# Rescheduling of the last sequence's attention, LoRA, WKV and gating stages beside the previous sequence's experts

A Trainium2 kernel in raw Bass, reviewed for correctness before it was run.

## The reference

~~~python
import numpy as np
import jax
import jax.numpy as jnp
def _softmax(x, axis=-1):
    return jax.nn.softmax(x, axis=axis)
def _gelu(x):
    return jax.nn.gelu(x, approximate=True)
def _silu(x):
    return jax.nn.silu(x)
def _sigmoid(x):
    return jax.nn.sigmoid(x)
def _layernorm(x, axis=-1, eps=1e-05):
    m = jnp.mean(x, axis=axis, keepdims=True)
    v = jnp.var(x, axis=axis, keepdims=True)
    return (x - m) / jnp.sqrt(v + eps)
def _scatter_add(tgt, idx, src, axis=0):
    return tgt.at[idx].add(src)
def _segment_sum(src, seg, n):
    return jax.ops.segment_sum(src, seg, n)
kernel_name = 'mk_sandwich_d2_jaxref_r8_a08c00'
def setup_inputs(seed: int=0):
    np.random.seed(seed)
    _w = jnp.asarray
    def _L0_attn_setup():
        import jax, jax.numpy as jnp
        import numpy as np
        D_MODEL = 128
        N_HEADS = 16
        D_HEAD = D_MODEL // N_HEADS
        M_SLOPE = 0.5
        BATCH = 2
        SEQ = 256
        def _alibi_bias(n_heads, seq_len, m, dtype):
            slopes = m ** jnp.arange(n_heads, dtype=dtype)
            pos = jnp.arange(seq_len, dtype=dtype)
            dist = jnp.abs(pos[:, None] - pos[None, :])
            return -dist[None, :, :] * slopes[:, None, None]
        key = jax.random.key(seed)
        k1, k2, k3 = jax.random.split(key, 3)
        x = jax.random.normal(k1, (BATCH, SEQ, D_MODEL), dtype=jnp.float32)
        qkv_w = jax.random.normal(k2, (3 * D_MODEL, D_MODEL), dtype=jnp.float32) * (1.0 / np.sqrt(D_MODEL))
        qkv_b = jnp.zeros((3 * D_MODEL,), dtype=jnp.float32)
        out_w = jax.random.normal(k3, (D_MODEL, D_MODEL), dtype=jnp.float32) * (1.0 / np.sqrt(D_MODEL))
        out_b = jnp.zeros((D_MODEL,), dtype=jnp.float32)
        return {'x': x, 'qkv_w': qkv_w, 'qkv_b': qkv_b, 'out_w': out_w, 'out_b': out_b}
    _L0_attn_in = _L0_attn_setup()
    def _L0_ffn_setup():
        import jax, jax.numpy as jnp
        import numpy as np
        B, S, IN, OUT, E, R = (8, 512, 128, 128, 8, 8)
        LORA_ALPHA = 16
        SCALING = LORA_ALPHA / R
        key = jax.random.key(seed)
        k = jax.random.split(key, 6)
        x = jax.random.normal(k[0], (B, S, IN), dtype=jnp.float32)
        base_w = jax.random.normal(k[1], (OUT, IN), dtype=jnp.float32) * 0.02
        base_b = jnp.zeros((OUT,), dtype=jnp.float32)
        lora_A = jax.random.normal(k[2], (IN, R), dtype=jnp.float32) * 0.02
        lora_B = jax.random.normal(k[3], (E, R, OUT), dtype=jnp.float32) * 0.02
        router_w = jax.random.normal(k[4], (E, IN), dtype=jnp.float32) * 0.02
        router_b = jnp.zeros((E,), dtype=jnp.float32)
        return {'x': x, 'base_w': base_w, 'base_b': base_b, 'lora_A': lora_A, 'lora_B': lora_B, 'router_w': router_w, 'router_b': router_b}
    _L0_ffn_in = _L0_ffn_setup()
    def _L1_attn_setup():
        import jax, jax.numpy as jnp
        from jax import lax
        import numpy as np
        B, T, C = (8, 256, 128)
        ATT_SCALE = 1.0
        LN_EPS = 1e-05
        def _layernorm(x, g, b):
            mu = jnp.mean(x, axis=-1, keepdims=True)
            var = jnp.mean(jnp.square(x - mu), axis=-1, keepdims=True)
            return (x - mu) * lax.rsqrt(var + LN_EPS) * g + b
        def _wkv_scan(k, v, td):
            kT = jnp.swapaxes(k, 0, 1)
            vT = jnp.swapaxes(v, 0, 1)
            def step(carry, kv):
                num, den = carry
                kt, vt = kv
                den = den * td + kt
                num = num * td + kt * vt
                return ((num, den), num / (den + 1e-08))
            z = jnp.zeros((k.shape[0], k.shape[2]), dtype=k.dtype)
            _, wkvT = lax.scan(step, (z, z), (kT, vT))
            return jnp.swapaxes(wkvT, 0, 1)
        def _reference_tuple_inner(x, time_decay, time_mix_k, time_mix_v, time_mix_r, Wk, Wv, Wr, Wo, ln_g, ln_b):
            x = _layernorm(x, ln_g, ln_b)
            last_x = jnp.pad(x[:, :-1], ((0, 0), (1, 0), (0, 0)))
            k = (x * time_mix_k + last_x * (1.0 - time_mix_k)) @ Wk.T
            v = (x * time_mix_v + last_x * (1.0 - time_mix_v)) @ Wv.T
            r = (x * time_mix_r + last_x * (1.0 - time_mix_r)) @ Wr.T
            k = k * ATT_SCALE
            td = jnp.exp(time_decay)
            wkv = _wkv_scan(jnp.exp(k), v, td)
            out = jax.nn.sigmoid(r) * wkv @ Wo.T
            new_state = x[:, -1:]
            return (out, new_state)
        key = jax.random.key(seed)
        ks = jax.random.split(key, 10)
        scale = 1.0 / np.sqrt(C)
        x = jax.random.normal(ks[0], (B, T, C), dtype=jnp.float32)
        Wk = jax.random.normal(ks[1], (C, C), dtype=jnp.float32) * scale
        Wv = jax.random.normal(ks[2], (C, C), dtype=jnp.float32) * scale
        Wr = jax.random.normal(ks[3], (C, C), dtype=jnp.float32) * scale
        Wo = jax.random.normal(ks[4], (C, C), dtype=jnp.float32) * scale
        decay_init = jnp.linspace(0.1, 0.45, C, dtype=jnp.float32)
        time_decay = jnp.log(decay_init / (1.0 - decay_init))
        time_mix_k = jax.random.uniform(ks[5], (1, 1, C), dtype=jnp.float32) * 0.375
        time_mix_v = jax.random.uniform(ks[6], (1, 1, C), dtype=jnp.float32) * 0.5
        time_mix_r = jax.random.uniform(ks[7], (1, 1, C), dtype=jnp.float32) * 0.375
        ln_g = jnp.ones((C,), dtype=jnp.float32)
        ln_b = jnp.zeros((C,), dtype=jnp.float32)
        return {'x': x, 'time_decay': time_decay, 'time_mix_k': time_mix_k, 'time_mix_v': time_mix_v, 'time_mix_r': time_mix_r, 'Wk': Wk, 'Wv': Wv, 'Wr': Wr, 'Wo': Wo, 'ln_g': ln_g, 'ln_b': ln_b}
    _L1_attn_in = _L1_attn_setup()
    def _L1_ffn_setup():
        import jax, jax.numpy as jnp
        import numpy as np
        B, S, D, E, K = (2, 256, 128, 8, 2)
        H = 4 * D
        key = jax.random.key(seed)
        ks = jax.random.split(key, 6)
        x = jax.random.normal(ks[0], (B, S, D), dtype=jnp.float32)
        lim_g = np.sqrt(6.0 / (D + E)).astype(np.float32)
        W_gate = jax.random.uniform(ks[1], (D, E), minval=-lim_g, maxval=lim_g, dtype=jnp.float32)
        lim1 = np.sqrt(1.0 / D).astype(np.float32)
        lim2 = np.sqrt(1.0 / H).astype(np.float32)
        W1 = jax.random.uniform(ks[2], (E, D, H), minval=-lim1, maxval=lim1, dtype=jnp.float32)
        b1 = jax.random.uniform(ks[3], (E, H), minval=-lim1, maxval=lim1, dtype=jnp.float32)
        W2 = jax.random.uniform(ks[4], (E, H, D), minval=-lim2, maxval=lim2, dtype=jnp.float32)
        b2 = jax.random.uniform(ks[5], (E, D), minval=-lim2, maxval=lim2, dtype=jnp.float32)
        return {'x': x, 'W_gate': W_gate, 'W1': W1, 'b1': b1, 'W2': W2, 'b2': b2}
    _L1_ffn_in = _L1_ffn_setup()
    _d = {'L0_attn_x': _L0_attn_in['x'], 'L0_attn_qkv_w': _L0_attn_in['qkv_w'], 'L0_attn_qkv_b': _L0_attn_in['qkv_b'], 'L0_attn_out_w': _L0_attn_in['out_w'], 'L0_attn_out_b': _L0_attn_in['out_b'], 'L0_ffn_base_w': _L0_ffn_in['base_w'], 'L0_ffn_base_b': _L0_ffn_in['base_b'], 'L0_ffn_lora_A': _L0_ffn_in['lora_A'], 'L0_ffn_lora_B': _L0_ffn_in['lora_B'], 'L0_ffn_router_w': _L0_ffn_in['router_w'], 'L0_ffn_router_b': _L0_ffn_in['router_b'], 'L1_attn_time_decay': _L1_attn_in['time_decay'], 'L1_attn_time_mix_k': _L1_attn_in['time_mix_k'], 'L1_attn_time_mix_v': _L1_attn_in['time_mix_v'], 'L1_attn_time_mix_r': _L1_attn_in['time_mix_r'], 'L1_attn_Wk': _L1_attn_in['Wk'], 'L1_attn_Wv': _L1_attn_in['Wv'], 'L1_attn_Wr': _L1_attn_in['Wr'], 'L1_attn_Wo': _L1_attn_in['Wo'], 'L1_attn_ln_g': _L1_attn_in['ln_g'], 'L1_attn_ln_b': _L1_attn_in['ln_b'], 'L1_ffn_W_gate': _L1_ffn_in['W_gate'], 'L1_ffn_W1': _L1_ffn_in['W1'], 'L1_ffn_b1': _L1_ffn_in['b1'], 'L1_ffn_W2': _L1_ffn_in['W2'], 'L1_ffn_b2': _L1_ffn_in['b2']}
    _x0 = _d['L0_attn_x']
    _d['L0_attn_x'] = jax.random.normal(jax.random.fold_in(jax.random.key(seed), 1), (8, 512, 128), dtype=_x0.dtype)
    del _x0
    return _d
def reference(L0_attn_x, L0_attn_qkv_w, L0_attn_qkv_b, L0_attn_out_w, L0_attn_out_b, L0_ffn_base_w, L0_ffn_base_b, L0_ffn_lora_A, L0_ffn_lora_B, L0_ffn_router_w, L0_ffn_router_b, L1_attn_time_decay, L1_attn_time_mix_k, L1_attn_time_mix_v, L1_attn_time_mix_r, L1_attn_Wk, L1_attn_Wv, L1_attn_Wr, L1_attn_Wo, L1_attn_ln_g, L1_attn_ln_b, L1_ffn_W_gate, L1_ffn_W1, L1_ffn_b1, L1_ffn_W2, L1_ffn_b2):
    def _L0_attn_ref(x, qkv_w, qkv_b, out_w, out_b):
        import jax, jax.numpy as jnp
        import numpy as np
        D_MODEL = 128
        N_HEADS = 16
        D_HEAD = D_MODEL // N_HEADS
        M_SLOPE = 0.5
        BATCH = 2
        SEQ = 256
        def _alibi_bias(n_heads, seq_len, m, dtype):
            slopes = m ** jnp.arange(n_heads, dtype=dtype)
            pos = jnp.arange(seq_len, dtype=dtype)
            dist = jnp.abs(pos[:, None] - pos[None, :])
            return -dist[None, :, :] * slopes[:, None, None]
        batch, seq_len, d_model = x.shape
        qkv = x @ qkv_w.T + qkv_b
        qkv = qkv.reshape(batch, seq_len, N_HEADS, 3 * D_HEAD).transpose(0, 2, 1, 3)
        q, k, v = jnp.split(qkv, 3, axis=-1)
        scale = jnp.sqrt(jnp.asarray(D_HEAD, dtype=x.dtype))
        scores = jnp.einsum('bhid,bhjd->bhij', q, k) / scale
        scores = scores + _alibi_bias(N_HEADS, seq_len, M_SLOPE, x.dtype)[None]
        attn = jax.nn.softmax(scores, axis=-1)
        out = jnp.einsum('bhij,bhjd->bhid', attn, v)
        out = out.transpose(0, 2, 1, 3).reshape(batch, seq_len, d_model)
        return out @ out_w.T + out_b
    def _L0_ffn_ref(x, base_w, base_b, lora_A, lora_B, router_w, router_b):
        import jax, jax.numpy as jnp
        import numpy as np
        B, S, IN, OUT, E, R = (8, 512, 128, 128, 8, 8)
        LORA_ALPHA = 16
        SCALING = LORA_ALPHA / R
        result = jnp.einsum('bsd,od->bso', x, base_w) + base_b
        logits = jnp.einsum('bsd,ed->bse', x, router_w) + router_b
        gating = jax.nn.softmax(logits, axis=-1).astype(jnp.bfloat16)
        mid = jnp.einsum('bsd,dr->bsr', x, lora_A)
        lora_out = jnp.einsum('bsr,erd,bse->bsd', mid, lora_B, gating.astype(jnp.float32))
        return result + lora_out * SCALING
    def _L1_attn_ref(x, time_decay, time_mix_k, time_mix_v, time_mix_r, Wk, Wv, Wr, Wo, ln_g, ln_b):
        import jax, jax.numpy as jnp
        from jax import lax
        import numpy as np
        B, T, C = (8, 256, 128)
        ATT_SCALE = 1.0
        LN_EPS = 1e-05
        def _layernorm(x, g, b):
            mu = jnp.mean(x, axis=-1, keepdims=True)
            var = jnp.mean(jnp.square(x - mu), axis=-1, keepdims=True)
            return (x - mu) * lax.rsqrt(var + LN_EPS) * g + b
        def _wkv_scan(k, v, td):
            kT = jnp.swapaxes(k, 0, 1)
            vT = jnp.swapaxes(v, 0, 1)
            def step(carry, kv):
                num, den = carry
                kt, vt = kv
                den = den * td + kt
                num = num * td + kt * vt
                return ((num, den), num / (den + 1e-08))
            z = jnp.zeros((k.shape[0], k.shape[2]), dtype=k.dtype)
            _, wkvT = lax.scan(step, (z, z), (kT, vT))
            return jnp.swapaxes(wkvT, 0, 1)
        def _reference_tuple_inner(x, time_decay, time_mix_k, time_mix_v, time_mix_r, Wk, Wv, Wr, Wo, ln_g, ln_b):
            x = _layernorm(x, ln_g, ln_b)
            last_x = jnp.pad(x[:, :-1], ((0, 0), (1, 0), (0, 0)))
            k = (x * time_mix_k + last_x * (1.0 - time_mix_k)) @ Wk.T
            v = (x * time_mix_v + last_x * (1.0 - time_mix_v)) @ Wv.T
            r = (x * time_mix_r + last_x * (1.0 - time_mix_r)) @ Wr.T
            k = k * ATT_SCALE
            td = jnp.exp(time_decay)
            wkv = _wkv_scan(jnp.exp(k), v, td)
            out = jax.nn.sigmoid(r) * wkv @ Wo.T
            new_state = x[:, -1:]
            return (out, new_state)
        return _reference_tuple_inner(x, time_decay, time_mix_k, time_mix_v, time_mix_r, Wk, Wv, Wr, Wo, ln_g, ln_b)[0]
    def _L1_ffn_ref(x, W_gate, W1, b1, W2, b2):
        import jax, jax.numpy as jnp
        import numpy as np
        B, S, D, E, K = (2, 256, 128, 8, 2)
        H = 4 * D
        gate = jnp.einsum('bsd,de->bse', x, W_gate)
        kth = jax.lax.top_k(gate, K)[0][..., -1:]
        mask = jax.nn.softmax(jnp.where(gate >= kth, gate, -jnp.inf), axis=-1)
        h = jax.nn.relu(jnp.einsum('bsd,edh->bseh', x, W1) + b1)
        y = jnp.einsum('bseh,ehd->bsed', h, W2) + b2
        return (y * mask[..., None]).mean(axis=-2)
    x = L0_attn_x
    x = x + _layernorm(_L0_attn_ref(_layernorm(x, axis=-1), L0_attn_qkv_w, L0_attn_qkv_b, L0_attn_out_w, L0_attn_out_b), axis=-1)
    x = x + _layernorm(_L0_ffn_ref(_layernorm(x, axis=-1), L0_ffn_base_w, L0_ffn_base_b, L0_ffn_lora_A, L0_ffn_lora_B, L0_ffn_router_w, L0_ffn_router_b), axis=-1)
    x = x + _layernorm(_L1_attn_ref(_layernorm(x, axis=-1), L1_attn_time_decay, L1_attn_time_mix_k, L1_attn_time_mix_v, L1_attn_time_mix_r, L1_attn_Wk, L1_attn_Wv, L1_attn_Wr, L1_attn_Wo, L1_attn_ln_g, L1_attn_ln_b), axis=-1)
    x = x + _layernorm(_L1_ffn_ref(_layernorm(x, axis=-1), L1_ffn_W_gate, L1_ffn_W1, L1_ffn_b1, L1_ffn_W2, L1_ffn_b2), axis=-1)
    return x
_drawn_inputs = setup_inputs
def setup_inputs(seed=0):
    import zlib
    import numpy as np
    out = dict(_drawn_inputs(seed))
    spreads = {'L0_attn_qkv_b': (0.0, 0.1),
     'L0_attn_out_b': (0.0, 0.1),
     'L0_ffn_base_b': (0.0, 0.1),
     'L0_ffn_router_b': (0.0, 0.73),
     'L1_attn_ln_g': (1.0, 0.2),
     'L1_attn_ln_b': (0.0, 0.1)}
    factors = {'L0_ffn_router_w': 3.288}
    for name, (base, spread) in spreads.items():
        noise = np.random.default_rng([zlib.crc32(name.encode()), seed]).standard_normal(out[name].shape)
        drawn = base * np.exp(spread * noise) if base else spread * noise
        out[name] = jnp.asarray(drawn.astype(out[name].dtype))
    for name, factor in factors.items():
        out[name] = (out[name] * factor).astype(out[name].dtype)
    return out
~~~

## The kernel before

This version passed the check below.

Parts that the change does not touch are left out, as marked.

~~~python
from contextlib import ExitStack
import numpy as np
import concourse.bass as bass
from concourse import mybir
F32 = mybir.dt.float32
BF16 = mybir.dt.bfloat16
ALU = mybir.AluOpType
ACT = mybir.ActivationFunctionType
AX = mybir.AxisListType
P = 128
BATCH, SEQ, D = 8, 512, 128
NT = SEQ // P
HEADS, DH = 16, 8
HG = 4
GROUPS = HEADS // HG
EXPERTS, HID = 8, 512
HB = HID // P
RANK, LORA_E = 8, 8
LORA_SCALE = 16.0 / RANK
EPS = 1e-5
WKV_EPS = 1e-8
SLOTS = [(0, 0), (0, 1), (1, 0), (1, 1), (0, 2), (2, 0)]
BIAS_ROW = DH * len(SLOTS)
MAX_ROW = BIAS_ROW + 3 * NT
CONST_ROWS = 3 * NT + 2
UNITS = HEADS * NT
STEPS = GROUPS * NT
BANK_MAX = (0, 1)
BANK_EXP = (2, 3)
BANK_OUT = 4
BANK_A, BANK_B, BANK_C = 5, 6, 7
EARLY_STEPS = 2
FILL = """lora_mm lora_stats lora_norm_out - lora_res - - wkv_norm - wkv_t
    wkv_mix1 wkv_k wkv_v wkv_den wkv_num wkv_gate wkv_inv - - wkv_out
    wkv_stats wkv_res moe_norm moe_t moe_gate moe_top moe_exp moe_share""".split()
LORA = "lora_t lora_route lora_logits lora_exp lora_outer lora_outer_t".split()
FINISH = ["moe_sum_t", "moe_sum_stats", "moe_res"]
UNITS_E = EXPERTS * HB
BESIDE = {2: (("head_norm3", "i"),), 3: (("heads_t", "i"),), 4: (("attn_mm", "i"),), 5: (("attn_stats", "i"),),
          7: (("attn_res", "i"),), 9: (("lora_norm", "i"),),
          **{11 + 2 * k: ((f, "i"),) for k, f in enumerate(LORA)}}
PREPARE = {12: ("pre_stats",), 15: ("pre_norm",), 19: ("pre_t",), 20: ("qk_mm",), 21: ("qk_scale",),
           22: ("v_mm", "qk_hi"), 24: ("qk_mid",), 26: ("store_parts",)}
ROWS_AT = {0: (0,), **{HB * e - 3: (e,) for e in range(1, EXPERTS)}}
LAST_FROM = 10
FIRST_MAX = 7
MAX_IN_STEP = (1, 1, 4, 4, 4, 4, 4, 4, 3, 3)
UNITS_BEFORE = UNITS - sum(MAX_IN_STEP)
FIRST_GROUP_AT = 22
def timeline(q, i, n):
    seq = {"q": q, "i": i, "n": n}
    yield "loads", i, n
    started = UNITS_E - LAST_FROM - len(LORA) if i is None else 0
    slots = iter([[(f if k >= started else "-", q, None)] + [(p, n, None) for p in PREPARE.get(k, ())] for k, f in enumerate(FILL)])
    for s in range(EARLY_STEPS, STEPS):
        for h4 in range(HG):
            yield "score", i, (s, h4)
            if h4 % 2:
                yield from next(slots)
            if h4 == 1 and s % NT == 1 and s > NT:
                yield "head_t", i, s // NT - 1
        yield from step_end(i, s)
    yield "share_t", q, None
    yield "weigh", i, STEPS - 1
    yield "stacks", n, None
    yield "head_out", i, GROUPS - 1
    yield "v_bias", n, None
    u = 0
    for k in range(UNITS_E):
        yield "expert", q, k
        if k == 1:
            yield "head_t", i, GROUPS - 1
        if n is not None or k < LAST_FROM:
            for name, who in BESIDE.get(k, ()):
                yield name, seq[who], None
        else:
            yield (LORA + FILL)[k - LAST_FROM], i, None
        if k >= FIRST_MAX:
            left = UNITS_BEFORE - u
            for _ in range(min(left, 2 if left > UNITS_E - k else 1)):
                yield "score_max", n, u
                u += 1
            if k == FIRST_GROUP_AT:
                yield "max_t", n, 0
    yield "expert_sum", q, None
    finish = iter([(f, q, None) for f in FINISH])
    for s in range(EARLY_STEPS):
        for h4 in range(HG):
            yield "score", n, (s, h4)
            if h4 % 2 and (f := next(finish, None)):
                yield f
        yield from step_end(n, s)
def step_end(i, s):
    if s > 0:
        yield "weigh", i, s - 1
    if s % NT == 0 and s > 0:
        yield "head_out", i, s // NT - 1
    if s % NT == 1 and s > NT:
        yield "head_norm", i, s // NT - 1
    if s % NT == 2 and s // NT + 1 < GROUPS:
        yield "max_t", i, s // NT + 1
def max_units(s, h4):
    if s >= len(MAX_IN_STEP) or h4 >= MAX_IN_STEP[s]:
        return ()
    return (UNITS_BEFORE + sum(MAX_IN_STEP[:s]) + h4,)
def opening():
    for name in ("first_load", "pre_stats", "pre_norm", "pre_t", "qk_mm", "qk_scale", "v_mm", "qk_hi", "v_bias", "qk_mid",
                 "store_parts", "stacks"):
        yield name, 0, None
    for u in range(UNITS_BEFORE):
        yield "score_max", 0, u
        if u + 1 == HG * NT + 4:
            yield "max_t", 0, 0
    for s in range(EARLY_STEPS):
        for h4 in range(HG):
            yield "score", 0, (s, h4)
        yield from step_end(0, s)
    yield "tables", 0, None
def row_bank(b):
    return BANK_MAX[0] if isinstance(b, int) and b >= BATCH - 2 else BANK_C
def run_pieces(order, pieces):
    for name, seq, arg in order:
        if seq is not None and name in pieces:
            pieces[name](seq, arg) if arg is not None else pieces[name](seq)
def rounds(eng, pieces):
    run_pieces(opening(), pieces)
    run_pieces(timeline(None, 0, 1), pieces)
    with eng.Fori(0, BATCH - 2) as q:
        run_pieces(timeline(q, q + 1, q + 2), pieces)
    run_pieces(timeline(BATCH - 2, BATCH - 1, None), pieces)
    run_pieces(timeline(BATCH - 1, None, None), pieces)
def at(b, k, of):
    return b * of + k
def layer_norms_attention_lora_wkv_moe_kernel(nc, t):
    ctx = ExitStack()
    with ctx:
        def sb(name, shape, dt=F32):
            return ctx.enter_context(nc.sbuf_tensor(name, shape, dt))
        def sem(name):
            return ctx.enter_context(nc.semaphore(name))
        ps = ctx.enter_context(nc.psum_tensor("ps", [P, 8, SEQ], F32))
        def bank4(n, w=D):
            return ps[:, n, 0:NT * w].rearrange("p (t w) -> p t w", t=NT)
        ident = sb("ident", [P, P])
        identb = sb("identb", [P, P], BF16)
# ... lines 146 to 155 left out
        wkk, wkv_, wkr, wko = (sb(n, [P, D]) for n in ("wkk", "wkv_", "wkr", "wko"))
        w_gate = sb("w_gate", [P, EXPERTS])
        w1 = sb("w1", [P, EXPERTS, HID])
        w2 = sb("w2", [P, EXPERTS * HB, D])
        b1 = sb("b1", [P, EXPERTS * HB])
# ... lines 161 to 176 left out
        LN = ("a", "ao", "b", "bo", "c", "co", "d", "do")
# ... lines 178 to 181 left out
        normed = {n: sb(f"normed_{n}", [P, NT, D]) for n in LN}
        h_t = {n: sb(f"h_t_{n}", [P, SEQ]) for n in ("a", "b", "d")}
        qk = [sb(f"qk{i}", [P, SEQ]) for i in range(2)]
        qk_rest = [sb(f"qk_rest{i}", [P, SEQ]) for i in range(2)]
# ... lines 186 to 192 left out
        probs = sb("probs", [P, 2, HG, SEQ])
        heads_t = sb("heads_t", [P, SEQ])
        inv_sum = sb("inv_sum", [P, NT, HG])
        heads = sb("heads", [P, NT, HEADS, DH])
# ... lines 197 to 209 left out
        rstd2 = sb("rstd2", [P, NT])
        rstd12 = sb("rstd12", [P, NT])
        xs_t = sb("xs_t", [P, 1 + SEQ])
        delta = sb("delta", [P, SEQ])
        mixed = [sb(f"mixed{i}", [P, SEQ]) for i in range(3)]
        exp_k = sb("exp_k", [P, SEQ])
        exp_r = sb("exp_r", [P, SEQ])
        kv = sb("kv", [P, SEQ])
        den = sb("den", [P, SEQ])
        num = sb("num", [P, SEQ])
        den_eps = sb("den_eps", [P, SEQ])
        wkv = sb("wkv", [P, SEQ])
        gates = sb("gates", [P, NT, EXPERTS])
        top = sb("top", [P, NT, 8])
        chosen = sb("chosen", [P, NT, EXPERTS])
        gate_sh = sb("gate_sh", [P, NT, EXPERTS])
        gate_exp = sb("gate_exp", [P, NT, EXPERTS])
        gate_kept = sb("gate_kept", [P, NT, EXPERTS])
        gate_sum = sb("gate_sum", [P, NT])
        gate_inv = sb("gate_inv", [P, NT])
        share = sb("share", [P, NT, EXPERTS])
        share_rest = sb("share_rest", [P, NT, EXPERTS])
        share_parts = sb("share_parts", [P, NT, P], BF16)
        share_t = sb("share_t", [P, SEQ], BF16)
        share_row = sb("share_row", [P, 2, SEQ])
        hidden = sb("hidden", [P, 2, SEQ])
        b1_col = hidden[:].rearrange("p k n -> p (k n)")[:, 0:UNITS_E * 3 * EXPERTS].rearrange(
            "p (n c) -> p n c", c=3 * EXPERTS)
        moe_t = sb("moe_t", [P, SEQ])
        result = sb("result", [P, NT, D])
        names = [f"{a}_{n}" for n in LN for a in ("stats", "moments", "vareps", "rstd", "normed")]
        names += """loaded_pre loaded_attn loaded cleared_stacks pool_consts cleared consts_ready skip_mm x_skip_loaded skip_sum skip_hi skip_rest skip_done td_done
            x_loaded out_stored res_a res_b res_c res_d
            ht_a_mm ht_a qk_mm v_mm qk_scaled qk_hi qk_rest1 qk_mid qk_lo v_done parts_stored
            stacks_loaded s1_ready s1_used max_mm max_hi_s max_lo_s mrow0 mrow1
            s2_ready probs_done pv_done ov_done heads_t_s heads_mm inv_s heads_s heads_all_mm heads_all_s
            attn_mm attn_s
            ht_b_mm ht_b rm_mm logits_s rmax_s rshift_s rexp_s rsum_s rinv_s gating_s mid_s outer_s
            outer_mm outer_t_s lora_mm
            c_var1 c_vareps2 c_rstd2 xs_mm xs_s delta_s mix_s wkv_k_mm wkv_v_mm wkv_r_mm expk_s expr_s kv_s
            den_s num_s deneps_s denr_s winv_s wkv_s wkvo_mm
            ht_d_mm ht_d gate_mm gates_s top_s chosen_s gshift_s gexp_s gkept_s gsum_s ginv_s share_s
            shi_s srest_s smid_s slo_s share_mm share_t_s row_mm row_s z_mm hidden_s y_mm y_s yt_mm
            """.split()
        S = {n: sem(n) for n in names}
        block = ctx.enter_context(nc.Block())
        loads_pre = [(ident[:], t["ident"]), (wq[:], t["wq"]), (wk[:], t["wk"]), (wv[:], t["wv"]),
                     (bq[:], t["bq"]), (bk[:], t["bk"]), (bv[:], t["bv"].partition_broadcast(P))]
        loads_attn = [
            (q_stack[BIAS_ROW:BIAS_ROW + CONST_ROWS, :, :], t["q_rows"]),
            (k_stack[BIAS_ROW:BIAS_ROW + CONST_ROWS, :, :], t["k_rows"]),
            (identb[:], t["identb"]), (diag[:], t["diag"])]
        loads = [
            (wo[:], t["wo"]), (bo[:], t["bo"].partition_broadcast(P)),
            (w_rm[:, 0:LORA_E], t["route_w"]), (w_rm[:, LORA_E:], t["lora_a"]),
            (b_route[:], t["route_b"].partition_broadcast(P)), (w_base[:], t["base_w"]),
            (lora_b[0:LORA_E * RANK, :], t["lora_b"]), (lora_b[LORA_E * RANK:LORA_E * RANK + 1, :], t["base_b"]),
            (decay[:], t["decay"]), (ln_g[:], t["ln_g"]), (ln_b[:], t["ln_b"]),
            (mix_k[:], t["mix_k"]), (mix_v[:], t["mix_v"]), (mix_r[:], t["mix_r"]),
            (wkk[:], t["wkk"]), (wkv_[:], t["wkv"]), (wkr[:], t["wkr"]), (wko[:], t["wko"]),
            (w_gate[:], t["w_gate"]), (b1[:], t["b1"]),
            (b2x3[0:8, :], t["b2"]), (b2x3[8:16, :], t["b2"]), (b2x3[16:24, :], t["b2"]),
            (pick[:], t["pick"]),
            (w1[:], t["w1"].rearrange("e d h -> d e h")),
            (w2[:], t["w2"].rearrange("e (n p) d -> p (e n) d", p=P)),
        ]
        LOADED_PRE, LOADED_ATTN, LOADED = (16 * len(x) for x in (loads_pre, loads_attn, loads))
        SLOT_DMAS = 2 * len(SLOTS) + 1
        def unit(u):
            return u // (HG * NT), u // NT % HG + u // (HG * NT) * HG, u % NT
        @block.sync
        def _(sp):
# ... lines 282 to 284 left out
            def loads_x(i, n=None):
                if i is not None:
                    if not isinstance(i, int) or i > 0:
                        sp.wait_ge(S["res_a"], at(i, 0, 1))
                    fetch(x_skip, i, "x_skip_loaded")
                if n is not None:
                    sp.wait_ge(S["normed_a"], at(n, 0, 1))
                    fetch(x_in, n, "x_loaded")
# ... lines 293 to 298 left out
            def build_stacks(b):
                sp.wait_ge(S["parts_stored"], at(b, 1, 1) * 32)
                if not isinstance(b, int) or b > 0:
                    sp.wait_ge(S["pv_done"], at(b - 1, STEPS, STEPS))
                for s, pair in enumerate(SLOTS):
                    for i, stack in ((0, q_stack), (1, k_stack)):
                        sp.dma_start(stack[DH * s:DH * s + DH, :, :],
# ... lines 306 to 328 left out
            rounds(sp, {"first_load": first_loads, "loads": loads_x,
                        "store_parts": store_parts, "stacks": build_stacks, "max_t": max_rows, "moe_res": store})
            sp.wait_ge(S["out_stored"], 16 * (BATCH + 1))
        @block.gpsimd
        def _(pool):
# ... lines 334 to 355 left out
                pool.tensor_tensor(var1[:], var1[:], rstd["c"][:], ALU.mult).then_inc(S["c_var1"], 1)
                pool.wait_ge(S["c_var1"], at(b, 2, 2))
                pool.tensor_tensor(var1[:], var1[:], eps[:], ALU.add).then_inc(S["c_vareps2"], 1)
                pool.wait_ge(S["c_vareps2"], at(b, 1, 1))
                pool.tensor_tensor(rstd2[:], var1[:], minus_half[:], ALU.pow).then_inc(S["c_rstd2"], 1)
                pool.wait_ge(S["c_rstd2"], at(b, 1, 2))
                pool.tensor_tensor(rstd12[:], rstd2[:], rstd["c"][:], ALU.mult).then_inc(S["c_rstd2"], 1)
            def split_rest(b):
                for i in range(2):
                    pool.wait_ge(S["qk_hi"], at(b, i + 1, 2))
                    pool.tensor_tensor(qk_rest[i][:], qk[i][:], qk_parts[i][:, 0, :], ALU.subtract
                                       ).then_inc(S["qk_rest1"], 1)
            def split_low(b):
                for i in range(2):
                    pool.wait_ge(S["qk_mid"], at(b, i + 1, 2))
                    pool.tensor_tensor(qk_parts[i][:, 2, :], qk_rest[i][:], qk_parts[i][:, 1, :], ALU.subtract
                                       ).then_inc(S["qk_lo"], 1)
            def lora_res(b):
                rsqrt(b, "c")
                rsqrt_twice(b)
            rounds(pool, {
                "pre_stats": lambda b: rsqrt(b, "a"), "qk_hi": split_rest, "qk_mid": split_low,
                "attn_stats": lambda b: rsqrt(b, "ao"), "attn_res": lambda b: rsqrt(b, "b"),
                "lora_stats": lambda b: rsqrt(b, "bo"), "lora_res": lora_res,
                "wkv_stats": lambda b: rsqrt(b, "co"), "wkv_res": lambda b: rsqrt(b, "d"),
                "moe_sum_stats": lambda b: rsqrt(b, "do")})
        @block.scalar
        def _(act):
            def transposed(b, n):
                act.wait_ge(S[f"ht_{n}_mm"], at(b, 1, 1))
                act.activation(h_t[n][:], ps[:, {"a": BANK_MAX[0], "b": BANK_B, "d": BANK_C}[n], :], ACT.Copy
                               ).then_inc(S[f"ht_{n}"], 1)
            def high(b):
                for i in range(2):
                    act.wait_ge(S["qk_scaled"], at(b, i + 1, 2))
                    act.activation(qk_parts[i][:, 0, :], qk[i][:], ACT.Copy).then_inc(S["qk_hi"], 1)
            def middle(b):
                for i in range(2):
                    act.wait_ge(S["qk_rest1"], at(b, i + 1, 2))
                    act.activation(qk_parts[i][:, 1, :], qk_rest[i][:], ACT.Copy).then_inc(S["qk_mid"], 1)
            def exps(b, where):
                s, h = where
                if s >= 2 and h == 0:
                    act.wait_ge(S["pv_done"], at(b, s - 1, STEPS))
                n = HG * s + h
                act.wait_ge(S["s2_ready"], at(b, n + 1, UNITS))
                act.activation(probs[:, s % 2, h, :], ps[:, BANK_EXP[n % 2], :], ACT.Exp
                               ).then_inc(S["probs_done"], 1)
            def head_out(b, g):
                act.wait_ge(S["pv_done"], at(b, NT * (g + 1), STEPS))
                act.activation(heads_t[:], ps[:, BANK_OUT, :], ACT.Copy).then_inc(S["heads_t_s"], 1)
            def heads_transposed(b):
                act.wait_ge(S["heads_all_mm"], at(b, 1, 1))
                act.activation(heads_all_t[:], ps[:, BANK_A, :], ACT.Copy).then_inc(S["heads_all_s"], 1)
            def route_exps(b):
                act.wait_ge(S["rshift_s"], at(b, 1, 1))
                act.activation(route_exp[:], shifted[:], ACT.Exp).then_inc(S["rexp_s"], 1)
            def outer_transposed(b):
                act.wait_ge(S["outer_mm"], at(b, 1, 1))
                act.activation(outer_t[:], ps[:, BANK_A, :], ACT.Copy).then_inc(S["outer_t_s"], 1)
            def wkv_transposed(b):
                act.wait_ge(S["xs_mm"], at(b, 1, 1))
                act.activation(xs_t[:, 1:], ps[:, BANK_B, :], ACT.Identity, bias=ln_b[:], scale=ln_g[:]
                               ).then_inc(S["xs_s"], 1)
            def exp_keys(b):
                act.wait_ge(S["wkv_k_mm"], at(b, 1, 1))
                act.activation(exp_k[:], ps[:, BANK_C, :], ACT.Exp).then_inc(S["expk_s"], 1)
            def exp_receptance(b):
                act.wait_ge(S["wkv_r_mm"], at(b, 1, 1))
                act.activation(exp_r[:], ps[:, BANK_C, :], ACT.Exp, scale=-1.0).then_inc(S["expr_s"], 1)
            def gate_exps(b):
                act.wait_ge(S["gshift_s"], at(b, 1, 1))
                act.activation(gate_exp[:], gate_sh[:], ACT.Exp).then_inc(S["gexp_s"], 1)
            def shares_transposed(b):
                act.wait_ge(S["share_mm"], at(b, 1, 1))
                act.activation(share_t[:], ps[:, BANK_B, :].bitcast(BF16)[:, 0:SEQ], ACT.Copy
                               ).then_inc(S["share_t_s"], 1)
            def share_rows(b, k):
                for e in ROWS_AT.get(k, ()):
                    act.wait_ge(S["row_mm"], at(b, e + 1, EXPERTS))
                    if e >= 2:
                        act.wait_ge(S["hidden_s"], at(b, HB * (e - 1), UNITS_E))
                    act.activation(share_row[:, e % 2, :], ps[:, row_bank(b), :], ACT.Copy).then_inc(S["row_s"], 1)
            def expert_sum(b):
                act.wait_ge(S["y_mm"], at(b, 1, 1))
                act.activation(moe_t[:], ps[:, BANK_OUT, :], ACT.Copy).then_inc(S["y_s"], 1)
            def tables(b):
                act.wait_ge(S["loaded"], LOADED)
                act.activation(td[:], decay[:], ACT.Exp).then_inc(S["td_done"], 1)
            rounds(act, {
                "tables": tables,
                "pre_t": lambda b: transposed(b, "a"), "qk_hi": high, "qk_mid": middle, "score": exps,
                "head_out": head_out, "heads_t": heads_transposed,
                "lora_t": lambda b: transposed(b, "b"), "lora_exp": route_exps, "lora_outer_t": outer_transposed,
                "wkv_t": wkv_transposed, "wkv_k": exp_keys, "wkv_v": exp_receptance,
                "moe_t": lambda b: transposed(b, "d"), "moe_exp": gate_exps, "share_t": shares_transposed,
                "expert": share_rows, "expert_sum": expert_sum})
        @block.tensor
        def _(pe):
            def mm(out, lhs, rhs, start=True, stop=True, **kw):
                return pe.matmul(out, lhs, rhs, start=start, stop=stop, skip_group_check=True, **kw)
            def tables(b):
                pe.wait_ge(S["loaded"], LOADED)
                pe.wait_ge(S["consts_ready"], 1)
                for n in range(EXPERTS * HB):
                    last = mm(ps[0:3 * EXPERTS, BANK_B, 0:D], b1_col[:, n, :], w2[:, n, :],
                              start=(n == 0), stop=(n == EXPERTS * HB - 1))
                last.then_inc(S["skip_mm"], 1)
            def transposes(b, n, bank, done):
                if isinstance(b, int) and b == 0:
                    pe.wait_ge(S["loaded_pre"], LOADED_PRE)
                pe.wait_ge(S[f"normed_{n}"], at(b, 1, 1))
# ... lines 468 to 470 left out
            def project(b):
                pe.wait_ge(S["ht_a"], at(b, 1, 1))
                if not isinstance(b, int) or b > 0:
                    pe.wait_ge(S["max_lo_s"], at(b - 1, GROUPS, GROUPS))
                mm(ps[:, BANK_MAX[1], :], wq[:], h_t["a"][:]).then_inc(S["qk_mm"], 1)
                mm(ps[:, BANK_A, :], wk[:], h_t["a"][:]).then_inc(S["qk_mm"], 1)
            def project_values(b):
                pe.wait_ge(S["qk_scaled"], at(b, 2, 2))
# ... lines 479 to 493 left out
            def max_transpose(b, g):
                pe.wait_ge(S["s1_used"], at(b, 2 + (g + 1) * HG * NT, UNITS))
                if g == 0 and (not isinstance(b, int) or b > 0):
                    pe.wait_ge(S["outer_t_s"], at(b - 1, 1, 1))
                if g >= 2:
                    pe.wait_ge(S["heads_s"], at(b, g - 1, GROUPS))
                pe.transpose(ps[0:HG * NT, BANK_A, 0:P], maxima[:, g % 2, :], ident[:]).then_inc(S["max_mm"], 1)
            def score(b, where):
# ... lines 502 to 505 left out
                h, n = HG * g + h4, HG * s + h4
                if j == 0 and h4 == 0:
                    pe.wait_ge(S[f"mrow{g % 2}"], at(b, g // 2 + 1, GROUPS // 2) * 32)
                pe.wait_ge(S["probs_done"], at(b, n + 1, UNITS))
                bank = ps[:, BANK_EXP[n % 2], :]
                mm(bank, k_stack[:, h, j * P:(j + 1) * P], q_stack[:, h, :], stop=False)
                mm(bank[:, j * P:(j + 1) * P], identb[:], diag[:, h, :], start=False
                   ).then_inc(S["s2_ready"], 1)
            def weigh_values(b, s):
                g, j = s // NT, s % NT
                pe.wait_ge(S["probs_done"], at(b, 2 + HG * (s + 1), UNITS))
                if j == 0 and g > 0:
                    pe.wait_ge(S["heads_t_s"], at(b, g, GROUPS))
                for r in range(HG):
                    last = mm(ps[32 * r:32 * r + 32, BANK_OUT, :], v_aug[:, j, HG * g + r, :],
                              probs[:, s % 2, r, :], start=(j == 0), stop=(j == NT - 1), tile_position=(0, 32 * r))
                last.then_inc(S["pv_done"], 1)
            def head_transpose(b, g):
# ... lines 524 to 528 left out
                for i in range(NT):
                    last = pe.transpose(ps[:, BANK_A, i * P:(i + 1) * P], heads_t[:, i * P:(i + 1) * P], ident[:])
                last.then_inc(S["heads_mm"], 1)
            def heads_all(b):
# ... lines 533 to 537 left out
            def project_out(b):
                pe.wait_ge(S["heads_all_s"], at(b, 1, 1))
                for i in range(NT):
                    last = mm(ps[:, BANK_A, i * D:(i + 1) * D], heads_all_t[:, i * P:(i + 1) * P], wo[:])
                last.then_inc(S["attn_mm"], 1)
            def route(b):
                pe.wait_ge(S["ht_b"], at(b, 1, 1))
                for i in range(NT):
                    last = mm(ps[:, BANK_A, i * 16:(i + 1) * 16], h_t["b"][:, i * P:(i + 1) * P], w_rm[:])
                last.then_inc(S["rm_mm"], 1)
            def outer_transpose(b):
                pe.wait_ge(S["outer_s"], at(b, 1, 1))
                for i in range(NT):
                    last = pe.transpose(ps[:, BANK_A, i * P:(i + 1) * P], outer[:, i, :], ident[:])
                last.then_inc(S["outer_mm"], 1)
            def lora_out(b):
                pe.wait_ge(S["outer_t_s"], at(b, 1, 1))
                for i in range(NT):
                    out = ps[:, BANK_B, i * D:(i + 1) * D]
                    mm(out, h_t["b"][:, i * P:(i + 1) * P], w_base[:], stop=False)
                    last = mm(out, outer_t[:, i * P:(i + 1) * P], lora_b[:], start=False)
                last.then_inc(S["lora_mm"], 1)
            def wkv_keys(b):
                pe.wait_ge(S["mix_s"], at(b, 1, 3))
                mm(ps[:, BANK_C, :], wkk[:], mixed[0][:]).then_inc(S["wkv_k_mm"], 1)
            def wkv_values(b):
                pe.wait_ge(S["mix_s"], at(b, 2, 3))
                mm(ps[:, BANK_B, :], wkv_[:], mixed[1][:]).then_inc(S["wkv_v_mm"], 1)
                pe.wait_ge(S["mix_s"], at(b, 3, 3))
                pe.wait_ge(S["expk_s"], at(b, 1, 1))
                mm(ps[:, BANK_C, :], wkr[:], mixed[2][:]).then_inc(S["wkv_r_mm"], 1)
            def wkv_out(b):
                pe.wait_ge(S["wkv_s"], at(b, 1, 1))
                for i in range(NT):
                    last = mm(ps[:, BANK_B, i * D:(i + 1) * D], wkv[:, i * P:(i + 1) * P], wko[:])
                last.then_inc(S["wkvo_mm"], 1)
            def gate(b):
                pe.wait_ge(S["ht_d"], at(b, 1, 1))
                for i in range(NT):
                    last = mm(ps[:, BANK_B, i * EXPERTS:(i + 1) * EXPERTS], h_t["d"][:, i * P:(i + 1) * P], w_gate[:])
                last.then_inc(S["gate_mm"], 1)
            def share_transpose(b):
                pe.wait_ge(S["slo_s"], at(b, 1, 1))
                pe.wait_ge(S["smid_s"], at(b, 1, 1))
                shares = ps[:, BANK_B, :].bitcast(BF16)
                for i in range(NT):
                    last = pe.transpose(shares[:, i * P:(i + 1) * P], share_parts[:, i, :], identb[:])
                last.then_inc(S["share_mm"], 1)
            def down(b, n):
                pe.wait_ge(S["hidden_s"], at(b, n + 1, UNITS_E))
                return mm(ps[:, BANK_OUT, :], w2[:, n, :], hidden[:, n % 2, :], start=False, stop=(n == UNITS_E - 1))
            def expert_block(b, n):
                for e in ROWS_AT.get(n, ()):
                    if e == 0:
                        pe.wait_ge(S["share_t_s"], at(b, 1, 1))
                    else:
                        pe.wait_ge(S["row_s"], at(b, e, EXPERTS))
                    mm(ps[:, row_bank(b), :], pick[:, e, :], share_t[:]).then_inc(S["row_mm"], 1)
                if n >= 2:
                    pe.wait_ge(S["hidden_s"], at(b, n - 1, UNITS_E))
                e, k = n // HB, n % HB
                mm(ps[:, BANK_EXP[n % 2], :], w1[:, e, k * P:(k + 1) * P], h_t["d"][:]).then_inc(S["z_mm"], 1)
                if n == 0:
                    if not isinstance(b, int) or b < BATCH - 1:
                        pe.wait_ge(S["heads_t_s"], at(b + 1, GROUPS, GROUPS))
                    for k in range(3):
                        mm(ps[:, BANK_OUT, :], skip_parts[:, k, :], share_t[:], start=(k == 0), stop=False)
                else:
                    down(b, n - 1)
            def expert_sum(b):
                down(b, UNITS_E - 1).then_inc(S["y_mm"], 1)
            def expert_sum_transpose(b):
                pe.wait_ge(S["y_s"], at(b, 1, 1))
                for i in range(NT):
                    last = pe.transpose(ps[:, BANK_A, i * P:(i + 1) * P], moe_t[:, i * P:(i + 1) * P], ident[:])
                last.then_inc(S["yt_mm"], 1)
            rounds(pe, {
                "tables": tables,
                "pre_t": lambda b: transposes(b, "a", BANK_MAX[0], "ht_a_mm"), "qk_mm": project, "v_mm": project_values,
                "score_max": score_max, "max_t": max_transpose, "score": score, "weigh": weigh_values,
                "head_t": head_transpose, "heads_t": heads_all, "attn_mm": project_out,
                "lora_t": lambda b: transposes(b, "b", BANK_B, "ht_b_mm"), "lora_route": route,
                "lora_outer_t": outer_transpose, "lora_mm": lora_out,
                "wkv_t": lambda b: transposes(b, "c", BANK_B, "xs_mm"), "wkv_k": wkv_keys, "wkv_v": wkv_values,
                "wkv_out": wkv_out,
                "moe_t": lambda b: transposes(b, "d", BANK_C, "ht_d_mm"), "moe_gate": gate, "share_t": share_transpose,
                "expert": expert_block, "expert_sum": expert_sum, "moe_sum_t": expert_sum_transpose})
        @block.vector
        def _(dve):
            dve.memset(q_stack[:].bitcast(mybir.dt.uint32), 0).then_inc(S["cleared_stacks"], 1)
            def tables(b):
                dve.wait_ge(S["loaded"], LOADED)
# ... lines 630 to 641 left out
                R = 3 * EXPERTS
                dve.tensor_tensor(skip[:], ps[0:R, BANK_B, 0:D], b2x3[:], ALU.add).then_inc(S["skip_sum"], 1)
                dve.wait_ge(S["skip_sum"], 1)
                dve.tensor_copy(skip_parts[0:R, 0, :], skip[:]).then_inc(S["skip_hi"], 1)
# ... lines 646 to 656 left out
            def residual(b):
                return x_in if isinstance(b, int) and b == BATCH - 1 else x_res
            def norm_stats(b, n, src):
                for i in range(NT):
# ... lines 661 to 667 left out
            def normalize(b, n, src, scale=None, ready=None):
                if ready is None:
                    scale = rstd[n]
                    dve.wait_ge(S[f"rstd_{n}"], at(b, 1, 1))
                else:
                    dve.wait_ge(*ready)
                for i in range(NT):
# ... lines 675 to 721 left out
            def step_max(b, where):
                s, h4 = where
                for u in max_units(s, h4):
                    row_max(b, u)
            def attn_stats(b):
                dve.wait_ge(S["attn_mm"], at(b, 1, 1))
                for i in range(NT):
                    last = dve.tensor_tensor(attn[:, i, :], ps[:, BANK_A, i * D:(i + 1) * D], bo[:], ALU.add)
                last.then_inc(S["attn_s"], 1)
                dve.wait_ge(S["attn_s"], at(b, 1, 1))
                norm_stats(b, "ao", attn)
            def attn_res(b):
                normalize(b, "ao", attn)
                dve.wait_ge(S["x_skip_loaded"], at(b, 1, 1) * 16)
# ... lines 736 to 749 left out
            def route_outer(b):
# ... lines 751 to 759 left out
                dve.tensor_tensor(products, gating[:].unsqueeze(3).to_broadcast([P, NT, LORA_E, RANK]),
                                  mid[:].unsqueeze(2).to_broadcast([P, NT, LORA_E, RANK]), ALU.mult
                                  ).then_inc(S["outer_s"], 1)
            def lora_stats(b):
                dve.wait_ge(S["lora_mm"], at(b, 1, 1))
                norm_stats(b, "bo", bank4(BANK_B))
            def lora_res(b):
                add_residual(b, "bo", x_attn, residual(b), "res_b")
                norm_stats(b, "c", residual(b))
# ... lines 769 to 777 left out
            def wkv_mix2(b):
                mix(1, mix_v)
                mix(2, mix_r)
            def wkv_den(b):
                dve.wait_ge(S["expk_s"], at(b, 1, 1))
                dve.wait_ge(S["wkv_v_mm"], at(b, 1, 1))
                dve.tensor_tensor_scan(den[:], td_row[:], exp_k[:], 0.0, ALU.mult, ALU.add).then_inc(S["den_s"], 1)
                dve.tensor_tensor(kv[:], ps[:, BANK_B, :], exp_k[:], ALU.mult).then_inc(S["kv_s"], 1)
            def wkv_num(b):
                dve.wait_ge(S["kv_s"], at(b, 1, 1))
                dve.tensor_tensor_scan(num[:], td_row[:], kv[:], 0.0, ALU.mult, ALU.add).then_inc(S["num_s"], 1)
                dve.wait_ge(S["den_s"], at(b, 1, 1))
                dve.tensor_scalar(den_eps[:], den[:], WKV_EPS, None, ALU.add).then_inc(S["deneps_s"], 1)
            def wkv_gate(b):
                dve.wait_ge(S["expr_s"], at(b, 1, 1))
                dve.wait_ge(S["deneps_s"], at(b, 1, 1))
                dve.scalar_tensor_tensor(den[:], exp_r[:], 1.0, den_eps[:], ALU.add, ALU.mult).then_inc(S["denr_s"], 1)
            def wkv_inverse(b):
# ... lines 796 to 799 left out
                dve.tensor_tensor(wkv[:], num[:], den_eps[:], ALU.mult).then_inc(S["wkv_s"], 1)
            def wkv_stats(b):
                dve.wait_ge(S["wkvo_mm"], at(b, 1, 1))
                norm_stats(b, "co", bank4(BANK_B))
            def wkv_res(b):
                normalize(b, "co", bank4(BANK_B))
                add_residual(b, "co", residual(b), residual(b), "res_c")
# ... lines 807 to 843 left out
            def hidden_block(b, n):
                e = n // HB
                dve.wait_ge(S["z_mm"], at(b, n + 1, UNITS_E))
                dve.wait_ge(S["row_s"], at(b, e + 1, EXPERTS))
                dve.scalar_tensor_tensor(hidden[:, n % 2, :], ps[:, BANK_EXP[n % 2], :], neg_b1[:, n:n + 1],
# ... lines 849 to 872 left out
_OUT = (BATCH, SEQ, D)
# ... lines 874 to 897 left out
def kernel(**inputs):
# ... lines 899 to 924 left out
    t = {k: nc.dram_tensor(f"in_{k}", v.shape, mybir.dt.from_np(v.dtype), kind="ExternalInput").ap()
         for k, v in arrays.items()}
    t.update({k: t[k].bitcast(BF16) for k in ("identb", "diag", "q_rows", "k_rows", "pick")})
    t["out"] = nc.dram_tensor("out", _OUT, F32, kind="ExternalOutput").ap()
    t["parts"] = nc.dram_tensor("qk_parts_dram", (2, 3, P, SEQ), BF16, kind="Internal").ap()
# ... lines 930 to 933 left out
~~~

## The change

The final round used to run the second half of the last sequence's WKV and its gating with nothing beside them. The change packs all of the last sequence's remaining stages, from `head_norm3` to `moe_share`, into the 32 expert units of the sequence before it, using a per-unit table `LAST_BESIDE`. The last round then goes straight to its share transpose and experts. Because the previous sequence's experts still read `h_t["d"]`, the last sequence's transposed MoE input goes to `h_t["a"]`, chosen by `normed_t`.

~~~diff
--- before.py
+++ after.py
@@ -35,24 +35,25 @@
     wkv_stats wkv_res moe_norm moe_t moe_gate moe_top moe_exp moe_share""".split()
 LORA = "lora_t lora_route lora_logits lora_exp lora_outer lora_outer_t".split()
 FINISH = ["moe_sum_t", "moe_sum_stats", "moe_res"]
 UNITS_E = EXPERTS * HB
-BESIDE = {2: (("head_norm3", "i"),), 3: (("heads_t", "i"),), 4: (("attn_mm", "i"),), 5: (("attn_stats", "i"),),
-          7: (("attn_res", "i"),), 9: (("lora_norm", "i"),),
-          **{11 + 2 * k: ((f, "i"),) for k, f in enumerate(LORA)}}
+BESIDE = {2: ("head_norm3",), 3: ("heads_t",), 4: ("attn_mm",), 5: ("attn_stats",), 7: ("attn_res",),
+          9: ("lora_norm",), **{11 + 2 * k: (f,) for k, f in enumerate(LORA)}}
 PREPARE = {12: ("pre_stats",), 15: ("pre_norm",), 19: ("pre_t",), 20: ("qk_mm",), 21: ("qk_scale",),
            22: ("v_mm", "qk_hi"), 24: ("qk_mid",), 26: ("store_parts",)}
 ROWS_AT = {0: (0,), **{HB * e - 3: (e,) for e in range(1, EXPERTS)}}
-LAST_FROM = 10
+LAST_BESIDE = dict(enumerate((names.split("+") for names in """- - head_norm3 heads_t attn_mm attn_stats attn_res lora_norm
+    lora_t lora_route lora_logits lora_exp+lora_outer lora_outer_t lora_mm lora_stats lora_norm_out+lora_res
+    - wkv_norm wkv_t wkv_mix1 wkv_k wkv_v wkv_den wkv_num wkv_gate+wkv_inv wkv_out wkv_stats wkv_res
+    moe_norm moe_t moe_gate+moe_top moe_exp+moe_share""".split())))
 FIRST_MAX = 7
 MAX_IN_STEP = (1, 1, 4, 4, 4, 4, 4, 4, 3, 3)
 UNITS_BEFORE = UNITS - sum(MAX_IN_STEP)
 FIRST_GROUP_AT = 22
 def timeline(q, i, n):
-    seq = {"q": q, "i": i, "n": n}
     yield "loads", i, n
-    started = UNITS_E - LAST_FROM - len(LORA) if i is None else 0
-    slots = iter([[(f if k >= started else "-", q, None)] + [(p, n, None) for p in PREPARE.get(k, ())] for k, f in enumerate(FILL)])
+    slots = iter([[(f, q if i is not None else None, None)] + [(p, n, None) for p in PREPARE.get(k, ())]
+                  for k, f in enumerate(FILL)])
     for s in range(EARLY_STEPS, STEPS):
         for h4 in range(HG):
             yield "score", i, (s, h4)
             if h4 % 2:
@@ -69,13 +70,10 @@
     for k in range(UNITS_E):
         yield "expert", q, k
         if k == 1:
             yield "head_t", i, GROUPS - 1
-        if n is not None or k < LAST_FROM:
-            for name, who in BESIDE.get(k, ()):
-                yield name, seq[who], None
-        else:
-            yield (LORA + FILL)[k - LAST_FROM], i, None
+        for name in BESIDE.get(k, ()) if n is not None else LAST_BESIDE[k]:
+            yield name, i, None
         if k >= FIRST_MAX:
             left = UNITS_BEFORE - u
             for _ in range(min(left, 2 if left > UNITS_E - k else 1)):
                 yield "score_max", n, u
@@ -236,8 +234,10 @@
         b1_col = hidden[:].rearrange("p k n -> p (k n)")[:, 0:UNITS_E * 3 * EXPERTS].rearrange(
             "p (n c) -> p n c", c=3 * EXPERTS)
         moe_t = sb("moe_t", [P, SEQ])
         result = sb("result", [P, NT, D])
+        def normed_t(b, n):
+            return h_t["a" if n == "d" and isinstance(b, int) and b == BATCH - 1 else n]
         names = [f"{a}_{n}" for n in LN for a in ("stats", "moments", "vareps", "rstd", "normed")]
         names += """loaded_pre loaded_attn loaded cleared_stacks pool_consts cleared consts_ready skip_mm x_skip_loaded skip_sum skip_hi skip_rest skip_done td_done
             x_loaded out_stored res_a res_b res_c res_d
             ht_a_mm ht_a qk_mm v_mm qk_scaled qk_hi qk_rest1 qk_mid qk_lo v_done parts_stored
@@ -382,9 +382,9 @@
         @block.scalar
         def _(act):
             def transposed(b, n):
                 act.wait_ge(S[f"ht_{n}_mm"], at(b, 1, 1))
-                act.activation(h_t[n][:], ps[:, {"a": BANK_MAX[0], "b": BANK_B, "d": BANK_C}[n], :], ACT.Copy
+                act.activation(normed_t(b, n)[:], ps[:, {"a": BANK_MAX[0], "b": BANK_B, "d": BANK_C}[n], :], ACT.Copy
                                ).then_inc(S[f"ht_{n}"], 1)
             def high(b):
                 for i in range(2):
                     act.wait_ge(S["qk_scaled"], at(b, i + 1, 2))
@@ -573,9 +573,9 @@
                 last.then_inc(S["wkvo_mm"], 1)
             def gate(b):
                 pe.wait_ge(S["ht_d"], at(b, 1, 1))
                 for i in range(NT):
-                    last = mm(ps[:, BANK_B, i * EXPERTS:(i + 1) * EXPERTS], h_t["d"][:, i * P:(i + 1) * P], w_gate[:])
+                    last = mm(ps[:, BANK_B, i * EXPERTS:(i + 1) * EXPERTS], normed_t(b, "d")[:, i * P:(i + 1) * P], w_gate[:])
                 last.then_inc(S["gate_mm"], 1)
             def share_transpose(b):
                 pe.wait_ge(S["slo_s"], at(b, 1, 1))
                 pe.wait_ge(S["smid_s"], at(b, 1, 1))
@@ -595,9 +595,9 @@
                     mm(ps[:, row_bank(b), :], pick[:, e, :], share_t[:]).then_inc(S["row_mm"], 1)
                 if n >= 2:
                     pe.wait_ge(S["hidden_s"], at(b, n - 1, UNITS_E))
                 e, k = n // HB, n % HB
-                mm(ps[:, BANK_EXP[n % 2], :], w1[:, e, k * P:(k + 1) * P], h_t["d"][:]).then_inc(S["z_mm"], 1)
+                mm(ps[:, BANK_EXP[n % 2], :], w1[:, e, k * P:(k + 1) * P], normed_t(b, "d")[:]).then_inc(S["z_mm"], 1)
                 if n == 0:
                     if not isinstance(b, int) or b < BATCH - 1:
                         pe.wait_ge(S["heads_t_s"], at(b + 1, GROUPS, GROUPS))
                     for k in range(3):
~~~

## The check

The check is the build for the chip, then a run in the instruction-level simulator with its race detector on. The run must end, and the outputs must be finite and agree with the reference within bounds. The ways it can end:

A. it passes
B. a data race: two accesses to the same memory (SBUF, PSUM or DRAM) that nothing orders, a PSUM bank conflict among them
C. a semaphore race: a wait that different increments can meet, or an increment or clear that is not ordered with a wait and can change what the wait sees
D. deadlock or hang: instructions wait on each other for ever, whether the build finds the cycle, the simulator stops, or the run times out
E. NaN or inf turns up in an output or on the way
F. wrong values: finite, but they differ from the reference by more than the check allows
G. a read of memory that was never written or still holds another tile's data, or an access out of bounds
H. the build refuses the kernel: no space, an operand or instruction that the hardware rules do not allow, or a check of the builder such as low-precision accumulation
I. the chip stops the program with an error

## The review, before the run

Only `timeline(6, 7, None)` and `timeline(7, None, None)` change. With `n` set, `BESIDE` yields the same pieces for `i` as before. With `i` set, the slots still carry `q`.

**Schedule table.** `LAST_BESIDE` has 8 + 8 + 12 + 4 = 32 entries, so `LAST_BESIDE[k]` exists for k = 0..31. Joining the entries gives the six `BESIDE` stages, the six `LORA` stages and every named `FILL` stage, each once and in the old order. In the last round `i` is None, so neither the slots nor the table run anything a second time.

**Deadlock.** Every engine walks the same order, so a wait is safe if its increment lies in an earlier piece, or in the same piece with no cycle among the waits inside it. `moe_t` (k=29) waits for `normed_d` (k=28), and `gate` (k=30) waits for `ht_d` (k=29). Pool meets `wkv_stats` and `wkv_res` of 7 before `moe_sum_stats` of 6, as DVE does. No cycle was found.

**`h_t["d"]` / `h_t["a"]`.** This is the real hazard: z matmuls of sequence 6 at k=30 and 31 follow `moe_t` of 7 at k=29. The writer in `transposed`, the reader in `gate` and the reader in `expert_block` all use `normed_t`. Sequence 7 is a Python int in both rounds, and no moe piece sees it as a loop variable. The earlier readers of `h_t["a"]` are the projections of 7. They precede `ht_d_mm` on PE, and ACT waits for `ht_d_mm` before it writes.

**BANK_C.** Rows of 6 use `BANK_MAX[0]` because `b >= BATCH - 2`. The transpose for 7 therefore meets only the receptance exponent of 7, which DVE waits for (`expr_s`) before it reaches `normed_d`.

**BANK_B.** `share_t` of 6 is read before `share_t_s`, which PE waits for at expert 0. Within 7, `normed_d` follows DVE's reads of the WKV output, and `slo_s` follows its reads of the gates.

**BANK_OUT.** No moved piece touches the open accumulation of 6. Expert 0 of 7 starts it anew with no wait of its own. PE has already passed `pe.wait_ge(S["y_s"], ...)` in `expert_sum_transpose(6)`.

**BANK_A.** An old ordering path disappears here. `wkv_out(7)` used to make PE wait on DVE after `moe_res(6)`, and it no longer does. `moe_sum_t(7)` still waits on `y_s`, hence on `y_mm`, which needs all `hidden_s` of 7. DVE runs those blocks after `moe_res(6)`, so its reads of BANK_A are ordered.

**Other buffers of the last round.**
- `hidden`: DVE waits for `z_mm` of 7, issued after `down(6, 31)`.
- `BANK_EXP` and `share_row`: `down(6, 31)` waits for the 32nd `hidden_s` of 6 before PE issues any row or expert matmul of 7.
- `share_t`: ACT waits for `share_mm` of 7, after PE's last row matmul of 6.
- `share_parts` of 7: DVE has consumed `z_mm` of 6, later on PE than `share_transpose(6)`.
- `moe_t` (SBUF) is written only in `expert_sum`.

**Residual.** `residual(b)` gives `x_in` for 7 and `x_res` for 6, so `wkv_res(7)` before `moe_res(6)` does not overwrite what 6 needs. No load of `x_in` is issued with `n` None. `normed` and the norm semaphores are per norm, so "co" and "d" of 7 do not meet "do" of 6.

**Merged pieces.** `wkv_gate+wkv_inv`, `moe_gate+moe_top` and `lora_exp+lora_outer` now run back to back in the schedule's order. Their intermediate values have their own semaphores (`denr_s`, `gates_s`, `rexp_s`). The consuming waits are partly in omitted lines.

**Semaphore counts.** No semaphore sees 7 before 6: all stages of 6 up to `moe_share` ran in the slots or before them. Its later `y_s`, `yt_mm` and "do" steps still precede those of 7.

**Build and numerics.** No new buffer, shape or dtype appears. The arithmetic is unchanged.

The place that deserves the least trust is the reuse of `h_t["a"]`, since an alias in the omitted declarations would be invisible. Next is the BANK_A path through `hidden_s`.

A 90%, B 4%, C 1%, D 2%, E 0.5%, F 1.5%, G 0.5%, H 0.4%, I 0.1%

Forecast: A

## The result

The version passed the check.

## Which parts matter

Each of these was run through the same check:

- the change without its part at lines 39 to 41 (from `BESIDE = {2: (("head_norm3", "i"),), 3: (("heads_t", "i"),), 4: (("att`) of the kernel before: deadlocked ("DeadlockException: Deadlock detected! / simulate(): machine quiescent with 65 timeline(s) still parked — deadlock: /   core 0 I-148: parked on SemWait { wait: SyncWait { sync_type: semaphore, id: 176, ant_name: Some("max_lo_s"), wait_mode: sem_ge_imm, wait_value: Some(5), wait_reg: None }, receive_overhead_ns: 0 }")
- the change without its part at lines 577 to 599 (from `last = mm(ps[:, BANK_B, i * EXPERTS:(i + 1) * EXPERTS], h_t["d"][:, i `) of the kernel before: gave wrong values ("output 0 (8, 512, 128): relative error 2.066e-01 (under 2e-2 is asked for); farthest at (7, 405, 11): 3.9420526027679443 for -1.9964072704315186")

## Why

**The shared transposed input.** Sequence 7's `moe_t` is `LAST_BESIDE` entry 29, so in the schedule's order ACT writes its transposed input before sequence 6's z matmuls of units 30 and 31. Those matmuls read `h_t["d"]`. `normed_t` sends sequence 7 to `h_t["a"]` instead.

- Earlier readers of `h_t["a"]` for sequence 7 are the projections. PE passes them before the transposes that raise `ht_d_mm`, and ACT waits with `act.wait_ge(S[f"ht_{n}_mm"], at(b, 1, 1))` before it writes.
- Later readers follow `pe.wait_ge(S["ht_d"], at(b, 1, 1))` in `gate`. `expert_block` has no wait on `ht_d` of its own; `gate`, earlier on PE, has passed it.
- No later write to `h_t["a"]` exists, since `n` is None in both final rounds.

The writer and both readers must choose the same buffer. With the readers left on `h_t["d"]`, the run gave wrong values, "relative error 2.066e-01", "farthest at (7, 405, 11)". The bad element lies in sequence 7: its gate and experts read what `h_t["d"]` held from sequence 6. Two other slips were not run. One leaves only the writer on `h_t["d"]`. The other leaves all three there: ACT's write would be unordered with sequence 6's z matmul of unit 30, and that of unit 31, which PE issues after the wait in `gate`, would read sequence 7's data.

**The test inside `normed_t`.** It asks `isinstance(b, int)` first, so a loop variable gets the default buffer. The "d" pieces of sequence 7 run in `timeline(BATCH - 2, BATCH - 1, None)` and `timeline(BATCH - 1, None, None)`, where it is the integer 7. Inside the loop 7 is reached only as `q + 2`, by pieces that, where they use `h_t`, use `h_t["a"]` anyway.

**Pieces that vanish.** `run_pieces` skips any name that is not in `pieces`, without an error. The new loop yields `name, i, None`, so `BESIDE` has to hold plain names. With the old table kept, each name is a tuple such as `("head_norm3", "i")`, and every engine drops those stages whenever `n` is set.

That run deadlocked. The line printed is a wait for `max_lo_s` to reach 5, which is `at(1, 1, GROUPS)`: the first group of sequence 1. In `timeline(None, 0, 1)` the dropped `lora_outer_t` of sequence 0 belongs at k = 11 + 2·5 = 21, and `max_t` of sequence 1 comes after it at k = 22. There PE needs `pe.wait_ge(S["outer_t_s"], at(b - 1, 1, 1))`, a count of 1 that only the dropped piece could have supplied by then. PE's `max_transpose` is never issued, and the wait for 5 cannot be met. PE's place, and the path from `max_transpose` to `max_lo_s` through lines not printed, are inferred; the message shows one of 65 parked timelines.

**Completeness of the last table.** `LAST_BESIDE` has 8 + 8 + 12 + 4 = 32 entries and names every `LORA` and `FILL` stage once, in order. A misspelt name would be dropped in the same silent way (not run). In the last round the slots carry `q if i is not None else None`, which is None, so nothing runs twice.

**Banks under the new overlap.** Sequence 6's rows use `BANK_MAX[0]` through `row_bank`, which leaves `BANK_C` to sequence 7. `BANK_OUT` stays with sequence 6 until PE passes `pe.wait_ge(S["y_s"], at(b, 1, 1))` in `expert_sum_transpose`.

**What stays open.** The passing run covers the whole schedule, but no run removes a single wait on a bank. Some waits on `BANK_A` and `BANK_B` lie in lines not printed. No time is shown, so the gain from the packing is not established.

## On a chip

The simulator pass leaves real timing open, and nothing shown measures whether the packed schedule is faster. The Trainium skill's page "PSUM — Partial Sum Buffer" says that two engines on one bank and quadrant at the same time raise an error rather than stall, so the bank ordering traced here must hold on the chip too. No chip run is shown.

## The review in hindsight

The forecast of A was right. The deciding step was the `h_t` paragraph. It placed `moe_t` of 7 at k=29 before the z matmuls of 6 at k=30 and 31. It then checked that "The writer in `transposed`, the reader in `gate` and the reader in `expert_block` all use `normed_t`" and that sequence 7 is a Python int in both rounds. The run with the two readers left out failed in sequence 7, which confirms that this was a place of real risk.

The count of 32 entries and the comparison of stage names closed the other risk for the last table. For `BESIDE` the review gave one sentence, "With `n` set, `BESIDE` yields the same pieces for `i` as before." That is true, but it did not say that the table's format and the loop must change together, nor that `run_pieces` drops an unknown name silently. The run without that part deadlocked, so the sentence carried more weight than its length suggests.

## What to carry to other kernels

When stages are moved to overlap another sequence, list the buffers that the moved stages write and find the last reader of the old contents. If a buffer is redirected, check that the writer and every reader choose it by the same test, for loop variables as well as integers; two readers left behind gave finite wrong values here. When a schedule is a table of names and unknown names are skipped, count the entries and match each against the pieces, because a dropped stage raises no error where it is dropped; here it showed up later, as a wait that nothing could meet.
